# A change to a kernel

A Trainium2 kernel in Tile for eight cores. Each change is traced through the code before it is run; then its result is given, and at the end why.

## The inputs

From the reference program:

~~~python
kernel_name = 'mk_seq_postln_d1_jaxref_r8_28d2cb'
~~~

The reference program's inputs, by name, type and shape, before any split over the cores:

~~~text
L0_attn_x: bfloat16 [4, 1024, 128]
L0_attn_W_Q: bfloat16 [128, 128]
L0_attn_W_K: bfloat16 [128, 128]
L0_attn_W_V: bfloat16 [128, 128]
L0_attn_W_O: bfloat16 [128, 128]
L0_ffn_Wg: bfloat16 [128, 8]
L0_ffn_bg: bfloat16 [8]
L0_ffn_W1: bfloat16 [8, 128, 512]
L0_ffn_b1: bfloat16 [8, 512]
L0_ffn_W2: bfloat16 [8, 512, 128]
L0_ffn_b2: bfloat16 [8, 128]
~~~

## The kernel

This version passes the check below.

~~~python
import numpy as np
from contextlib import ExitStack
from concourse import bass, mybir
from concourse.masks import make_identity
BF = mybir.dt.bfloat16
F32 = mybir.dt.float32
A = mybir.AluOpType
F = mybir.ActivationFunctionType
AX = mybir.AxisListType
B, S, D, H, DK, E, HID = 4, 1024, 128, 16, 8, 8, 512
NQ = 512
NP = 3
SC = 1.0 / float(np.sqrt(8.0))
def input_shard_spec():
    return {"L0_attn_x": (("core_a", "core_b"), None, None)}
def _bf16(a):
    import ml_dtypes
    return np.ascontiguousarray(a.astype(np.float32)).astype(ml_dtypes.bfloat16)
def _tables():
    theta = 1.0 / 10000.0 ** (np.arange(0, DK, 2, dtype=np.float32) / DK)
    ang = np.arange(S, dtype=np.float32)[None, :] * theta.astype(np.float32)[:, None]
    cos, sin = np.cos(ang), np.sin(ang)
    cos8 = np.concatenate([cos, cos], 0)
    sin8 = np.concatenate([-sin, sin], 0)
    ktab = np.tile(np.concatenate([cos8, cos8, sin8, sin8], 0), (4, 1))
    qfull = np.tile(np.concatenate([cos8, sin8, cos8, sin8], 0), (4, 1))
    per = np.zeros((2, 128, NQ + 64), np.float32)
    rowid = np.zeros((2, 128, 4), np.float32)
    for p in range(2):
        q = np.arange(NQ)
        rows = 2 * q + p
        per[p, :, :256] = qfull[:, rows[:256]]
        per[p, :, 256:320] = rows[None, :64] >= np.arange(128)[:, None]
        per[p, :, 320:] = qfull[:, rows[256:]]
        rowid[p] = rows.reshape(4, 128).T
    return _bf16(ktab), _bf16(per), rowid
class K:
    pass
def kernel(tc, ins, outs):
    nc = tc.nc
    x = ins["L0_attn_x"]
    out = outs[0]
    ktab_np, per_np, rowid_np = _tables()
    ktab_d = nc.inline_tensor(ktab_np, name="ktab")
    per_d = nc.inline_tensor(per_np, name="pertab")
    rowid_d = nc.inline_tensor(rowid_np, name="rowidtab")
    st = ExitStack()
    with st:
        cp = st.enter_context(tc.sbuf_pool(name="const", bufs=1))
        wp = st.enter_context(tc.sbuf_pool(name="work", bufs=3))
        pa = st.enter_context(tc.psum_pool(name="pacc", bufs=2))
        pp = st.enter_context(tc.psum_pool(name="ps", bufs=3))
        cache = {}
        def acc_tile(shape, dt, name):
            return pa.tile(shape, dt, name=name, tag="acc")
        def ct(shape, dt, name):
            if name not in cache:
                cache[name] = cp.tile(shape, dt, name=name)
            return cache[name]
        ET = mybir.EngineType
        pro = ExitStack()
        pro.enter_context(tc.manual_schedule(engines={ET.PE, ET.DVE, ET.Activation, ET.Pool, ET.SP}))
        ident = cp.tile([128, 128], BF, name="ident")
        make_identity(nc, ident[:])
        zt = cp.tile([128, 2], BF, name="zt")
        nc.vector.memset(zt[:], 0.0)
        zp = acc_tile([2, 2], F32, "zp")
        nc.tensor.matmul(zp[:], lhsT=zt[:], rhs=zt[:], start=True, stop=True)
        par_pe = nc.tensor.partition_id() % 2
        for _ in range(58):
            nc.tensor.matmul(zp[:], lhsT=zt[:], rhs=zt[:], start=True, stop=True)
        wqk = cp.tile([128, 2, D], BF, name="wqk")
        xT = cp.tile([128, S], BF, name="xT")
        ktab = cp.tile([128, S], BF, name="ktabs")
        per = cp.tile([128, NQ + 64], BF, name="per")
        wvT = cp.tile([128, 128], BF, name="wvT")
        woT = cp.tile([128, 128], BF, name="woT")
        nc.scalar.dma_start(wqk[:, 0, :], ins["L0_attn_W_Q"][:, :])
        nc.scalar.dma_start(wqk[:, 1, :], ins["L0_attn_W_K"][:, :])
        xk = cp.tile([128, 8, D], BF, name="xk")
        xkv = x[0].rearrange("(t s) d -> s t d", s=128)
        nc.sync.dma_start(xk[:, 0:4, :], xkv[:, 0:4, :])
        pid = nc.sync.partition_id()
        par = pid % 2
        nc.sync.dma_start(per[:, 0:320], per_d[bass.ds(par, 1), :, 0:320].rearrange("o a b -> (o a) b"))
        nc.scalar.dma_start(ktab[:, 0:512], ktab_d[:, 0:512])
        wv = cp.tile([128, D], BF, name="wv")
        nc.sync.dma_start(wv[:], ins["L0_attn_W_V"][:, :])
        nc.sync.dma_start(xk[:, 4:8, :], xkv[:, 4:8, :])
        nc.sync.dma_start(ktab[:, 512:1024], ktab_d[:, 512:1024])
        nc.sync.dma_start(per[:, 320:576], per_d[bass.ds(par, 1), :, 320:576].rearrange("o a b -> (o a) b"))
        wo = cp.tile([128, D], BF, name="wo")
        nc.sync.dma_start(wo[:], ins["L0_attn_W_O"][:, :])
        xq = cp.tile([128, 2, 2, D], BF, name="xq")
        xv = x[0].rearrange("(c k p) d -> p k c d", c=4, p=2)
        nc.sync.dma_start(xq[:].rearrange("k h m d -> k (h m) d"), xv[bass.ds(par, 1)].rearrange("o k h f -> (o k) h f"))
        rowid = cp.tile([128, 4], F32, name="rowid")
        nc.sync.dma_start(rowid[:], rowid_d[bass.ds(par, 1)].rearrange("o a b -> (o a) b"))
        wg = cp.tile([128, E], BF, name="wg")
        nc.sync.dma_start(wg[:], ins["L0_ffn_Wg"][:, :])
        wgr0 = cp.tile([128, E], BF, name="wgr0")
        nc.sync.dma_start(wgr0[:], ins["L0_ffn_Wg"][0:1, :].rearrange("a b -> (a b)").partition_broadcast(128))
        b2 = cp.tile([E, D], BF, name="b2")
        nc.sync.dma_start(b2[:], ins["L0_ffn_b2"][:, :])
        w1 = cp.tile([128, E, HID], BF, name="w1")
        nc.sync.dma_start(w1[:], ins["L0_ffn_W1"][:, :, :].rearrange("e f h -> f e h"))
        w1r0 = cp.tile([128, E, HID], BF, name="w1r0")
        nc.sync.dma_start(w1r0[:], ins["L0_ffn_W1"][:, 0, :].partition_broadcast(128))
        w2 = cp.tile([128, E, 4, D], BF, name="w2")
        nc.sync.dma_start(w2[:], ins["L0_ffn_W2"][:, :, :].rearrange("e (c h) f -> h e c f", h=128))
        pq = cp.tile([128, H, 2, 2, 8], BF, name="pq")
        pk = cp.tile([128, H, 2, 2, 8], BF, name="pk")
        idv = ident[:].rearrange("d (h e) -> d h e", e=8)
        def build_perm(eng, a, b):
            for r in range(2):
                eng.tensor_copy(pq[:, a:b, r, 0, :], idv[:, a:b])
                eng.tensor_copy(pq[:, a:b, r, 1, 0:4], idv[:, a:b, 4:8])
                eng.tensor_copy(pq[:, a:b, r, 1, 4:8], idv[:, a:b, 0:4])
            for r in range(2):
                eng.tensor_copy(pk[:, a:b, 0, r, :], idv[:, a:b])
                eng.tensor_copy(pk[:, a:b, 1, r, 0:4], idv[:, a:b, 4:8])
                eng.tensor_copy(pk[:, a:b, 1, r, 4:8], idv[:, a:b, 0:4])
        build_perm(nc.gpsimd, 8, 16)
        va = cp.tile([128, 8, H, 32], BF, name="va")
        nc.gpsimd.memset(va[:, 0:4], 1.0)
        nc.gpsimd.memset(va[:, 4:8], 1.0)
        onec = cp.tile([128, 1], BF, name="onec")
        nc.gpsimd.memset(onec[:], 1.0)
        epsc = cp.tile([128, 1], F32, name="epsc")
        nc.gpsimd.memset(epsc[:], 1e-5)
        mhalf = cp.tile([128, 2], F32, name="mhalf")
        nc.gpsimd.memset(mhalf[:], -0.5)
        iot = cp.tile([128, 2, E], F32, name="iot")
        nc.gpsimd.iota(iot[:], pattern=[[0, 2], [1, E]], base=0, channel_multiplier=0, allow_small_or_imprecise_dtypes=True)
        mask = per[:, 256:320]
        x1h, x1l = [], []
        for part in range(2):
            th = cp.tile([128, 2, 128], BF, name=f"x1h{part}")
            nc.gpsimd.memset(th[:, :, 0:1], 1.0)
            tl = cp.tile([128, 2, 128], BF, name=f"x1l{part}")
            nc.gpsimd.memset(tl[:, :, 0:1], 0.0)
            x1h.append(th)
            x1l.append(tl)
        wgd = cp.tile([128, E], F32, name="wgd")
        wgh = cp.tile([128, E], BF, name="wgh")
        wgl = cp.tile([128, E], BF, name="wgl")
        nc.gpsimd.tensor_tensor(wgd[:], wg[:], wgr0[:], op=A.subtract)
        nc.gpsimd.tensor_copy(wgh[:], wgd[:])
        nc.gpsimd.tensor_tensor(wgl[:], wgd[:], wgh[:], op=A.subtract)
        nc.gpsimd.dma_start(wgh[0:1], ins["L0_ffn_bg"][:][None, :])
        wqp0 = cp.tile([128, 2, 128], BF, name="wqp0")
        wqpr = cp.tile([128, 2, 384], BF, name="wqpr")
        q2 = cp.tile([128, 4, NQ], BF, name="q2")
        k2 = cp.tile([128, 4, S], BF, name="k2")
        xTq = xT[:].rearrange("d (k p) -> d k p", p=2)
        def pad_mm(ps, a, b):
            for i, pm in enumerate((pq, pk)):
                nc.tensor.matmul(ps[:, i, 0:32 * (b - a)], lhsT=wqk[:, i, :], rhs=pm[:, a:b].rearrange("d h a b e -> d (h a b e)"), start=True, stop=True)
        def pad_g(g):
            w_ = acc_tile([128, 2, 128], F32, f"wps{g}")
            pad_mm(w_, 4 * g, 4 * g + 4)
            nc.vector.tensor_copy(wqpr[:, :, (g - 1) * 128:g * 128], w_[:])
        def xtrans(h):
            ps = acc_tile([128, 4, 128], BF, "xT_ps")
            for t in range(4):
                nc.tensor.transpose(ps[:, t, :], xk[:, 4 * h + t, :], ident[:])
            nc.vector.tensor_copy(xT[:, h * 512:(h + 1) * 512], ps[:].rearrange("d t s -> d (t s)"))
        def wtrans(dst, src, copy):
            ps = acc_tile([128, 128], BF, "wt_ps")
            nc.tensor.transpose(ps[:], src[:], ident[:])
            copy(dst[:], ps[:])
        def wpad(i, g):
            return wqp0[:, i, :] if g == 0 else wqpr[:, i, (g - 1) * 128:g * 128]
        def project_big(g, h):
            ps = pp.tile([128, 2, 512], F32, name="pj", tag="sc", offset=0)
            nc.tensor.matmul(ps[:, 0, 0:256].rearrange("p (k o) -> p k o", o=1), lhsT=wpad(0, g),
                             rhs=xTq[:, 256 * h:256 * h + 256, bass.ds(par_pe, 1)],
                             start=True, stop=True)
            nc.tensor.matmul(ps[:, 1, :], lhsT=wpad(1, g), rhs=xT[:, h * 512:(h + 1) * 512], start=True, stop=True)
            nc.vector.tensor_tensor(q2[:, g, h * 256:(h + 1) * 256], ps[:, 0, 0:256], per[:, h * 320:h * 320 + 256], op=A.mult)
            nc.vector.tensor_tensor(k2[:, g, h * 512:(h + 1) * 512], ps[:, 1, :], ktab[:, h * 512:(h + 1) * 512], op=A.mult)
        def project_k(g, h):
            pk_ = acc_tile([128, 512], F32, "pjk")
            nc.tensor.matmul(pk_[:], lhsT=wpad(1, g), rhs=xT[:, h * 512:(h + 1) * 512], start=True, stop=True)
            nc.vector.tensor_tensor(k2[:, g, h * 512:(h + 1) * 512], pk_[:], ktab[:, h * 512:(h + 1) * 512], op=A.mult)
        def project_q(gs, h):
            n = len(gs)
            pq_ = acc_tile([128, n, 256], F32, "pjq")
            for i, g in enumerate(gs):
                nc.tensor.matmul(pq_[:, i, :].rearrange("p (k o) -> p k o", o=1), lhsT=wpad(0, g),
                                 rhs=xTq[:, 256 * h:256 * h + 256, bass.ds(par_pe, 1)],
                                 start=True, stop=True)
            nc.vector.tensor_tensor(q2[:, gs[0]:gs[0] + n, h * 256:(h + 1) * 256], pq_[:],
                                    per[:, h * 320:h * 320 + 256].unsqueeze(1).broadcast_to([128, n, 256]), op=A.mult)
        def vproj(h, copy):
            ps = acc_tile([128, 4, 128], F32, "pv")
            for t in range(4):
                tt = 4 * h + t
                nc.tensor.matmul(ps[:, t, :], lhsT=xT[:, tt * 128:(tt + 1) * 128], rhs=wvT[:], start=True, stop=True)
            copy(va[:, 4 * h:4 * h + 4, :, 0:8], ps[:].rearrange("s t (h e) -> s t h e", e=8))
        o = cp.tile([128, 4, 128], BF, name="o")
        rz = cp.tile([128, 2, 2, H], F32, name="rz")
        class Acc:
            def __init__(self, part, gp):
                self.t = None
                self.part = part
                self.gp = gp
                self.first = [True] * 4
            def pv(self, rhs, t, g, j, q0, n):
                if self.t is None:
                    self.t = acc_tile([128, 2, 256], F32, f"acc{self.part}{self.gp}")
                nc.tensor.matmul(self.t[32 * j:32 * j + 32, g - 2 * self.gp, q0:q0 + n], lhsT=va[:, t, 4 * g + j, :], rhs=rhs,
                                 start=self.first[j], stop=True, skip_group_check=True)
                self.first[j] = False
            def normalize(self):
                part, gp = self.part, self.gp
                ob = wp.tile([128, 2, 256], BF, name="ob", bufs=2)
                nc.vector.tensor_copy(ob[:], self.t[:])
                yield
                tp_ = acc_tile([128, 2, 2, 4, 32], BF, "ob_ps")
                for c in range(2):
                    for gg in range(2):
                        nc.tensor.transpose(tp_[:, c, gg].rearrange("q j e -> q (j e)"), ob[:, gg, c * 128:(c + 1) * 128], ident[:])
                yield
                rv = rz[:, part, :, 8 * gp:8 * gp + 8]
                tv = tp_[:].rearrange("q c g j e -> q c (g j) e")
                nc.vector.reciprocal(rv, tv[:, :, :, 8])
                nc.vector.tensor_tensor(o[:, 2 * part:2 * part + 2, 64 * gp:64 * gp + 64].rearrange("p c (j e) -> p c j e", e=8),
                                        tv[:, :, :, 0:8], rv.unsqueeze(3).broadcast_to([128, 2, 8, 8]), op=A.mult)
        ahead = []
        def take():
            if not ahead:
                ahead.append([pp.tile([128, 2, 512], F32, name="sc", tag="sc", offset=0) for _ in range(2)])
            return ahead.pop()
        def warm(n):
            if not ahead:
                ahead.append([pp.tile([128, 2, 512], F32, name="sc", tag="sc", offset=0) for _ in range(2)])
            while n > 0:
                nc.tensor.matmul(ahead[0][0][:, 0, 0:min(n, 512)], lhsT=ident[:], rhs=xT[:, 0:min(n, 512)], start=True, stop=True)
                n -= 512
        def pair(acc, g, pieces, masked):
            base = 256 * acc.part
            sc = take()
            for (t, co, qo, n) in pieces:
                for j in range(4):
                    nc.tensor.matmul(sc[j // 2][:, j % 2, co:co + n],
                                     lhsT=k2[32 * j:32 * j + 32, g, t * 128:(t + 1) * 128],
                                     rhs=q2[32 * j:32 * j + 32, g, qo:qo + n],
                                     start=True, stop=True)
            pts, ms = [], []
            for jp in range(2):
                pt = wp.tile([128, 2, 512], BF, name="pt", bufs=10)
                nc.scalar.activation(pt[:], sc[jp][:], F.Exp, scale=SC)
                def msk(pt=pt):
                    v = pt[:].rearrange("p j (a b) -> p j a b", b=128)[:, :, 0:4:3, 0:64]
                    mv = mask.rearrange("p (a b c) -> p a b c", a=1, b=1).broadcast_to([128, 2, 2, 64])
                    (nc.gpsimd if acc.part or g == 1 else nc.vector).tensor_tensor(v, v, mv, op=A.mult)
                pts.append(pt)
                if masked:
                    ms.append(msk)
            def fin():
                for (t, co, qo, n) in pieces:
                    for j in range(4):
                        acc.pv(pts[j // 2][:, j % 2, co:co + n], t, g, j, qo - base, n)
            return ms, fin
        def odd_pair(acc, gp):
            part = acc.part
            sc = take()
            for gg in range(2):
                for i in range(2):
                    t = 4 * part + 2 * i + 1
                    for j in range(4):
                        nc.tensor.matmul(sc[j // 2][:, j % 2, gg * 128 + 64 * i:gg * 128 + 64 * i + 64],
                                         lhsT=k2[32 * j:32 * j + 32, 2 * gp + gg, t * 128:(t + 1) * 128],
                                         rhs=q2[32 * j:32 * j + 32, 2 * gp + gg, 64 * t:64 * t + 64],
                                         start=True, stop=True)
            pts, ms = [], []
            for jp in range(2):
                pt = wp.tile([128, 2, 4, 64], BF, name="pto", bufs=4)
                nc.scalar.activation(pt[:], sc[jp][:, :, 0:256].rearrange("p j (i c) -> p j i c", i=4), F.Exp, scale=SC)
                def msk(pt=pt):
                    mv = mask.rearrange("p (a b c) -> p a b c", a=1, b=1).broadcast_to([128, 2, 4, 64])
                    (nc.gpsimd if part or gp == 0 else nc.vector).tensor_tensor(pt[:], pt[:], mv, op=A.mult)
                pts.append(pt)
                ms.append(msk)
            def fin():
                for gg in range(2):
                    for i in range(2):
                        t = 4 * part + 2 * i + 1
                        for j in range(4):
                            acc.pv(pts[j // 2][:, j % 2, 2 * gg + i, :], t, 2 * gp + gg, j, 64 * t - 256 * part, 64)
            return ms, fin
        UA = [(0, 0, 0, 256), (1, 256, 128, 128), (2, 384, 128, 128)]
        UB = [[(0, 0, 256, 256), (1, 256, 256, 256)],
              [(2, 0, 256, 256), (3, 256, 256, 256)],
              [(4, 0, 256, 256), (5, 256, 384, 128), (6, 384, 384, 128)]]
        pvs_ = []
        def step(res):
            ms, f = res
            pvs_.append((ms, f))
        def drain(n):
            while len(pvs_) > n:
                ms, f = pvs_.pop(0)
                f()
        def emit_masks(hold=0):
            for ms, _ in pvs_[:len(pvs_) - hold]:
                while ms:
                    ms.pop(0)()
        def run(gen, n=99):
            for _ in range(n):
                if next(gen, StopIteration) is StopIteration:
                    break
        accs = {(p, gp): Acc(p, gp) for p in range(2) for gp in range(2)}
        def prep_w1(a, b):
            for e in range(a, b):
                nc.gpsimd.tensor_tensor(w1[:, e], w1[:, e], w1r0[:, e], op=A.subtract)
            if b == E:
                nc.gpsimd.dma_start(w1[0:1], ins["L0_ffn_b1"][:, :][None, :, :])
        def big_mm(g, h):
            ps = pp.tile([128, 2, 512], F32, name="pj", tag="sc", offset=0)
            nc.tensor.matmul(ps[:, 0, 0:256].rearrange("p (k o) -> p k o", o=1), lhsT=wpad(0, g),
                             rhs=xTq[:, 256 * h:256 * h + 256, bass.ds(par_pe, 1)],
                             start=True, stop=True)
            nc.tensor.matmul(ps[:, 1, :], lhsT=wpad(1, g), rhs=xT[:, h * 512:(h + 1) * 512], start=True, stop=True)
            return ps
        def big_mul(ps, g, h):
            nc.vector.tensor_tensor(q2[:, g, h * 256:(h + 1) * 256], ps[:, 0, 0:256], per[:, h * 320:h * 320 + 256], op=A.mult)
            nc.vector.tensor_tensor(k2[:, g, h * 512:(h + 1) * 512], ps[:, 1, :], ktab[:, h * 512:(h + 1) * 512], op=A.mult)
        build_perm(nc.vector, 0, 8)
        xtrans(0)
        w0 = acc_tile([128, 2, 128], F32, "wps0")
        pad_mm(w0, 0, 4)
        nc.scalar.copy(wqp0[:], w0[:])
        w1_ = acc_tile([128, 2, 128], F32, "wps1")
        pad_mm(w1_, 4, 8)
        nc.scalar.copy(wqpr[:, :, 0:128], w1_[:])
        pjq0 = pp.tile([128, 2, 512], F32, name="pjq0", tag="sc", offset=0)
        nc.tensor.matmul(pjq0[:, 0, 0:256].rearrange("p (k o) -> p k o", o=1), lhsT=wpad(0, 0),
                         rhs=xTq[:, 0:256, bass.ds(par_pe, 1)], start=True, stop=True)
        pjk0 = pp.tile([128, 2, 512], F32, name="pjk0", tag="sc", offset=0)
        nc.tensor.matmul(pjk0[:, 0, :], lhsT=wpad(1, 0), rhs=xT[:, 0:512], start=True, stop=True)
        nc.vector.tensor_tensor(q2[:, 0, 0:256], pjq0[:, 0, 0:256], per[:, 0:256], op=A.mult)
        for a_ in (0, 256):
            nc.vector.tensor_tensor(k2[:, 0, a_:a_ + 256], pjk0[:, 0, a_:a_ + 256], ktab[:, a_:a_ + 256], op=A.mult)
        pj1 = big_mm(1, 0)
        step(pair(accs[0, 0], 0, UA, True))
        big_mul(pj1, 1, 0)
        pad_g(2)
        emit_masks()
        step(pair(accs[0, 0], 1, UA, True))
        project_q([2], 0)
        project_k(2, 0)
        pad_g(3)
        emit_masks()
        pro.close()
        attm = ExitStack()
        st.enter_context(tc.manual_schedule(engines={ET.Activation}))
        st.enter_context(tc.manual_schedule(engines={ET.PE}))
        attv = ExitStack()
        attv.enter_context(tc.manual_schedule(engines={ET.Pool, ET.DVE}))
        steps = [("odd", 0, 0), (0, 2, 0), (0, 3, 0), ("odd", 0, 1),
                 (1, 0, 0), (1, 0, 1), (1, 1, 0), (1, 1, 1), (1, 0, 2), (1, 1, 2), ("odd", 1, 0),
                 (1, 2, 0), (1, 2, 1), (1, 2, 2), (1, 3, 2), ("odd", 1, 1), (1, 3, 0), (1, 3, 1)]
        def do_step(i):
            a, g, u = steps[i - 2]
            if a == "odd":
                step(odd_pair(accs[g, u], u))
            elif a == 0:
                step(pair(accs[0, g // 2], g, UA, True))
            else:
                step(pair(accs[1, g // 2], g, UB[u], u == 2))
            emit_masks(1)
        T = [K(), K()]
        T[0].eng, T[1].eng = nc.gpsimd, nc.gpsimd
        def lnstats(src, nm, ms=(0, 1)):
            stt = ct([128, 2, 6], F32, f"st{nm}")
            mv = ct([128, 2, 2], F32, f"mv{nm}")
            rs = ct([128, 2], F32, f"rs{nm}")
            a, b = ms[0], ms[-1] + 1
            for m in ms:
                nc.vector.bn_stats(stt[:, m, :], src[:, m, :])
            for m in ms:
                nc.vector.bn_aggr(mv[:, m, :], stt[:, m, :])
            nc.vector.tensor_scalar(rs[:, a:b], mv[:, a:b, 1], 1e-5, None, op0=A.add)
            nc.gpsimd.tensor_tensor(rs[:, a:b], rs[:, a:b], mhalf[:, a:b], op=A.pow)
            return mv, rs
        def post(part):
            k = T[part]
            n = str(part)
            k.ac = ct([128, 2, 128], F32, "ac" + n)
            k.live = set()
            oT_ps = acc_tile([128, 2, 128], BF, "oT_ps")
            for c in range(2):
                nc.tensor.transpose(oT_ps[:, c, :], o[:, 2 * part + c, :], ident[:])
            oT = ct([128, 256], BF, "oT" + n)
            nc.vector.tensor_copy(oT[:], oT_ps[:].rearrange("p c q -> p (c q)"))
            yield
            oTv = oT[:].rearrange("e (m k) -> e m k", m=2)
            y_ps = acc_tile([128, 2, 128], F32, "y_ps")
            for m in range(2):
                nc.tensor.matmul(y_ps[:, m, :], lhsT=oTv[:, m, :], rhs=woT[:], start=True, stop=True)
            xr = ct([128, 2, 128], F32, "xr" + n)
            nc.vector.tensor_tensor(xr[:], y_ps[:], xq[:, part], op=A.add)
            mv, rs = lnstats(xr, "a" + n)
            yield
            xh, xl = x1h[part], x1l[part]
            for m in range(2):
                nc.vector.tensor_scalar(xh[:, m, 1:128], xr[:, m, 1:128], mv[:, m, 0:1], rs[:, m:m + 1], op0=A.subtract, op1=A.mult)
            yield
            xT_ps = acc_tile([128, 1, 2, 128], BF, "xlT_ps")
            k.xf = ct([128, 2, 2, 128], BF, "xf" + n)
            for m in range(2):
                nc.tensor.transpose(xT_ps[:, 0, m, :], xh[:, m, :], ident[:])
            nc.vector.tensor_copy(k.xf[:, 0], xT_ps[:, 0])
            yield
            k.x1 = ct([128, 2, 128], F32, "x1" + n)
            for m in range(2):
                k.eng.tensor_scalar(k.x1[:, m, :], xr[:, m, :], mv[:, m, 0:1], rs[:, m:m + 1], op0=A.subtract, op1=A.mult)
            k.eng.tensor_tensor(xl[:, :, 1:128], k.x1[:, :, 1:128], xh[:, :, 1:128], op=A.subtract)
            yield
            xL_ps = acc_tile([128, 2, 128], BF, "xL_ps")
            for m in range(2):
                nc.tensor.transpose(xL_ps[:, m, :], xl[:, m, :], ident[:])
            nc.vector.tensor_copy(k.xf[:, 1], xL_ps[:])
            yield
            lg_ps = acc_tile([128, 2, E], F32, "lg_ps")
            for m in range(2):
                nc.tensor.matmul(lg_ps[:, m, :], lhsT=k.xf[:, 0, m, :], rhs=wgh[:], start=True, stop=False)
                nc.tensor.matmul(lg_ps[:, m, :], lhsT=k.xf[:, 0, m, :], rhs=wgl[:], start=False, stop=False)
                nc.tensor.matmul(lg_ps[:, m, :], lhsT=k.xf[:, 1, m, :], rhs=wgh[:], start=False, stop=True)
            lg = ct([128, 2, E], F32, "lg" + n)
            nc.vector.tensor_copy(lg[:], lg_ps[:])
            mx = ct([128, 2, 8], F32, "mx" + n)
            ix = ct([128, 2, 8], mybir.dt.uint32, "ix" + n)
            for m in range(2):
                nc.vector.max(mx[:, m, :], lg[:, m, :])
            ex = ct([128, 2, E], F32, "exl" + n)
            th = ct([128, 2, E], F32, "th" + n)
            nc.vector.tensor_tensor(ex[:], lg[:], mx[:, :, 0:1].broadcast_to([128, 2, E]), op=A.subtract)
            yield
            nc.scalar.activation(th[:], ex[:], F.Tanh, scale=0.5)
            for m in range(2):
                nc.vector.max_index(ix[:, m, :], mx[:, m, :], lg[:, m, :])
            ixf = ct([128, 2, 2], F32, "ixf" + n)
            nc.vector.tensor_copy(ixf[:], ix[:, :, 0:2])
            m0 = ct([128, 2, E], F32, "m0" + n)
            m1 = ct([128, 2, E], F32, "m1" + n)
            nc.vector.tensor_tensor(m0[:], iot[:], ixf[:, :, 0:1].broadcast_to([128, 2, E]), op=A.is_equal)
            nc.vector.tensor_tensor(m1[:], iot[:], ixf[:, :, 1:2].broadcast_to([128, 2, E]), op=A.is_equal)
            nc.vector.tensor_tensor(m0[:], m0[:], m1[:], op=A.add)
            nc.vector.tensor_scalar(m1[:], m0[:], 1e-8, None, op0=A.add)
            yield
            nc.vector.tensor_scalar(ex[:], th[:], -1.0, 1.0, op0=A.mult, op1=A.add)
            nc.vector.reciprocal(ex[:], ex[:])
            nc.vector.scalar_tensor_tensor(ex[:], th[:], 1.0, ex[:], op0=A.add, op1=A.mult)
            nc.vector.tensor_tensor(m1[:], m1[:], ex[:], op=A.mult)
            den = ct([128, 2], F32, "den" + n)
            nc.vector.tensor_reduce(den[:], m1[:], op=A.add, axis=AX.X)
            nc.vector.tensor_tensor(m0[:], m0[:], ex[:], op=A.mult)
            yield
            nc.vector.reciprocal(den[:], den[:])
            k.sel = ct([128, 2, E], F32, "sel" + n)
            nc.vector.tensor_tensor(k.sel[:], m0[:], den[:].unsqueeze(2).broadcast_to([128, 2, E]), op=A.mult)
            selb = ct([128, 2, E], BF, "selb" + n)
            nc.vector.tensor_copy(selb[:], k.sel[:])
            yield
            sT_ps = acc_tile([E, 2, 128], BF, "sT_ps")
            for m in range(2):
                nc.tensor.transpose(sT_ps[:, m, :], selb[:, m, :], ident[:])
            sT = ct([E, 2, 128], BF, "sT" + n)
            nc.vector.tensor_copy(sT[:], sT_ps[:])
            yield
            bb_ps = acc_tile([128, 2, 128], F32, "bb_ps")
            for m in range(2):
                nc.tensor.matmul(bb_ps[:, m, :], lhsT=sT[:, m, :], rhs=b2[:], start=True, stop=True)
            nc.vector.tensor_tensor(k.ac[:], bb_ps[:], (k.ac if k.live else k.x1)[:], op=A.add)
            k.live = {0, 1}
        hsA = cp.tile([128, NP, 4, 256], F32, name="hsA")
        half = [0]
        def w1_half():
            e, b = divmod(half[0], 2)
            half[0] += 1
            w = e + 1
            ps = acc_tile([128, 2, 256], F32, "hh")
            xf2 = T[0].xf[:, 0].rearrange("f m k -> f (m k)")
            for c in range(2):
                nc.tensor.matmul(ps[:, c, :], lhsT=w1[:, w, (2 * b + c) * 128:(2 * b + c + 1) * 128], rhs=xf2, start=True, stop=True)
            nc.vector.tensor_copy(hsA[:, e, 2 * b:2 * b + 2, :], ps[:])
        post0 = post(0)
        n00 = accs[0, 0].normalize()
        n01 = accs[0, 1].normalize()
        n10 = accs[1, 0].normalize()
        p0 = lambda n=1: run(post0, n)
        wt_o = lambda: wtrans(woT, wo, nc.vector.tensor_copy)
        pre = {
            5: [lambda: run(n00)],
            8: [lambda: run(n01)],
            9: [p0],
            10: [p0],
            11: [lambda: project_k(2, 1)],
            13: [w1_half],
            14: [w1_half],
            15: [lambda: run(n10)],
            16: [w1_half],
            17: [w1_half],
            18: [p0, w1_half],
            19: [p0, w1_half],
        }
        keep = {4: 2, 5: 3, 6: 3}
        hooks = {
            2: [lambda: project_q([3], 0), lambda: project_k(3, 0)],
            3: [lambda: wtrans(wvT, wv, nc.vector.tensor_copy), lambda: vproj(0, nc.vector.tensor_copy), lambda: xtrans(1)],
            5: [wt_o],
            4: [lambda: run(n00, 1), lambda: project_q([0, 1], 1)],
            6: [lambda: project_q([2, 3], 1), lambda: warm(256)],
            7: [lambda: run(n01, 1), lambda: project_k(0, 1), lambda: warm(512)],
            8: [lambda: vproj(1, nc.vector.tensor_copy), lambda: warm(512)],
            9: [lambda: project_k(1, 1), lambda: warm(256)],
            10: [lambda: project_k(3, 1), lambda: warm(384)],
            11: [p0, lambda: warm(512)],
            12: [p0, lambda: warm(256)],
            13: [lambda: warm(512)],
            14: [lambda: run(n10, 1), p0, lambda: warm(512)],
            15: [lambda: warm(768)],
            16: [lambda: warm(256)],
            17: [lambda: warm(256)],
            18: [lambda: warm(128)],
        }
        for i in range(2, 20):
            do_step(i)
            for f in pre.get(i, ()):
                f()
            if i >= 4:
                drain(keep.get(i, 2))
            for f in hooks.get(i, ()):
                f()
            if 5 <= i < 9:
                prep_w1(2 * i - 10, 2 * i - 8)
        ov = out[:, :, :].rearrange("b (h m k p) d -> h m k b (p d)", h=2, m=2, p=2)
        def wsl(w, e, c):
            if isinstance(e, int):
                return w[:, e, c, :] if w is w2 else w[:, e, c]
            v = w[:, bass.ds(e, 1)]
            return v[:, 0, c, :] if w is w2 else v[:, 0, c]
        class Hps:
            def __init__(self):
                self.t = pp.tile([128, 2, 512], F32, name="hps", tag="hps", offset=4096, bufs=2)
            def __getitem__(self, k):
                v = self.t[:].rearrange("p b (c q) -> p (b c) q", q=256)
                return v if k == slice(None) else v[k]
        def new_hps():
            return Hps()
        def w1_mm(part, e, ps=None):
            xf2 = T[part].xf[:, 0].rearrange("f m k -> f (m k)")
            if ps is None:
                ps = new_hps()
            for c in range(4):
                nc.tensor.matmul(ps[:, c, :], lhsT=wsl(w1, e, slice(c * 128, (c + 1) * 128)), rhs=xf2, start=True, stop=True)
            return ps
        def gelu_half(ps, hT, m):
            nc.scalar.activation(hT[:, :, m * 128:(m + 1) * 128], ps[:, :, m * 128:(m + 1) * 128] if not isinstance(ps, Hps) else ps[:][:, :, m * 128:(m + 1) * 128], F.Gelu_apprx_tanh)
        def gelu(ps, hT=None):
            if hT is None:
                hT = wp.tile([128, 4, 256], BF, name="hT", bufs=8)
            nc.scalar.activation(hT[:], ps[:], F.Gelu_apprx_tanh)
            return hT
        def w2_pe(part, e, hT, ms=(0, 1), yo=None):
            for m in ms:
                for c in range(4):
                    nc.tensor.matmul(yo[:, m, 0:128], lhsT=hT[:, c, m * 128:(m + 1) * 128], rhs=wsl(w2, e, c), start=(c == 0), stop=(c == 3))
            return yo
        def w2_acc(part, e, yo, ms=(0, 1)):
            k = T[part]
            for m in ms:
                nc.vector.scalar_tensor_tensor(k.ac[:, m, :], yo[:, m, 0:128], (k.sel[:, m, e:e + 1] if isinstance(e, int) else k.sel[:, m, bass.ds(e, 1)]),
                                               (k.ac if m in k.live else k.x1)[:, m, :], op0=A.mult, op1=A.add)
                k.live.add(m)
        def w2_mm(part, e, hT, ms=(0, 1)):
            w2_acc(part, e, w2_pe(part, e, hT, ms), ms)
        evs = {}
        for part in range(2):
            for m in range(2):
                evs[part, m] = cp.tile([128, 8, 128], BF, name=f"ev{part}{m}")
        fin = [cp.tile([128, 2, 128], BF, name=f"fin{p}") for p in range(2)]
        def stats0():
            return lnstats(T[0].ac, "b0")
        def final0(mv, rs):
            for m in range(2):
                nc.gpsimd.tensor_scalar(fin[0][:, m, :], T[0].ac[:, m, :], mv[:, m, 0:1], rs[:, m:m + 1], op0=A.subtract, op1=A.mult)
        def final1(yo):
            src = T[1].ac
            stt = ct([128, 2, 6], F32, "stf")
            mv = ct([128, 2, 2], F32, "mvf")
            sd = ct([128, 2], F32, "sdf")
            for m in range(2):
                w2_acc(1, 7, yo[m], (m,))
            for m in range(2):
                nc.vector.bn_stats(stt[:, m, :], src[:, m, :])
            for m in range(2):
                nc.vector.bn_aggr(mv[:, m, :], stt[:, m, :])
                nc.scalar.activation(sd[:, m:m + 1], mv[:, m, 1:2], F.Sqrt, bias=epsc[:])
            for m in range(2):
                nc.vector.reciprocal(sd[:, m:m + 1], sd[:, m:m + 1])
                nc.vector.tensor_scalar(fin[1][:, m, :], src[:, m, :], mv[:, m, 0:1], sd[:, m:m + 1], op0=A.subtract, op1=A.mult)
        def send(part, fin):
            e0, e1 = evs[part, 0], evs[part, 1]
            with tc.collective(replica_groups=[list(range(8))], shared_outs=[e0[:], e1[:]], sems=2) as cc:
                for m, ev in enumerate((e0, e1)):
                    cc.remote_dma_broadcast_einops(ev[:], fin[:, m, :], remote_sem=cc.sems[m], repeat="R p f -> S p R f")
                for m, ev in enumerate((e0, e1)):
                    cc.wait_inc(cc.sems[m], 16, acquire=[ev[:]])
            for m, ev in enumerate((e0, e1)):
                nc.sync.dma_start(ov[part, m], ev[:].rearrange("k (b p) d -> k b (p d)", p=2))
        def slow_attention():
            kid = hsA[:, 0].rearrange("p c q -> p (c q)")
            nc.gpsimd.iota(kid[:], pattern=[[1, S]], base=0, channel_multiplier=0, allow_small_or_imprecise_dtypes=True)
            k2x = ct([32, H, S], BF, "k2x")
            q2x = ct([32, H, NQ], BF, "q2x")
            k2v = k2x[:].rearrange("r (g j) s -> r g j s", j=4)
            q2v = q2x[:].rearrange("r (g j) s -> r g j s", j=4)
            for j in range(4):
                nc.sync.dma_start(k2v[:, :, j, :], k2[32 * j:32 * j + 32, :, :])
                nc.sync.dma_start(q2v[:, :, j, :], q2[32 * j:32 * j + 32, :, :])
            mb = hsA[:, 1].rearrange("p c q -> p (c q)")
            ssb = hsA[:, 2].rearrange("p c q -> p (c q)")
            pb = ct([128, S], BF, "pb")
            ptb = ct([128, 8, 128], BF, "ptb")
            vh = ct([128, 8, 9], BF, "vh")
            nm = ct([128, 1], F32, "nm")
            rr = ct([128, 1], F32, "rr")
            with tc.For_i(0, H, 1) as h:
                nc.vector.tensor_copy(vh[:], va[:, :, bass.ds(h, 1), 0:9].rearrange("p t o e -> p t (o e)"))
                with tc.For_i(0, 4, 1) as c:
                    nc.vector.tensor_scalar(mb[:], kid[:], rowid[:, bass.ds(c, 1)], -3.0e38, op0=A.is_gt, op1=A.mult)
                    for k0 in range(0, S, 512):
                        sps = acc_tile([128, 512], F32, "s_ps")
                        nc.tensor.matmul(sps[:], lhsT=q2x[:, bass.ds(h, 1), bass.ds(c * 128, 128)].rearrange("r o q -> r (o q)"),
                                         rhs=k2x[:, bass.ds(h, 1), k0:k0 + 512].rearrange("r o q -> r (o q)"), start=True, stop=True)
                        nc.vector.tensor_tensor(ssb[:, k0:k0 + 512], sps[:], mb[:, k0:k0 + 512], op=A.add)
                    nc.vector.tensor_reduce(nm[:], ssb[:], op=A.max, axis=AX.X)
                    nc.vector.tensor_scalar(nm[:], nm[:], -SC, None, op0=A.mult)
                    nc.scalar.activation(pb[:], ssb[:], F.Exp, bias=nm[:], scale=SC)
                    tps = acc_tile([128, 8, 128], BF, "t_ps")
                    for t in range(8):
                        nc.tensor.transpose(tps[:, t, :], pb[:, t * 128:(t + 1) * 128], ident[:])
                    nc.vector.tensor_copy(ptb[:], tps[:])
                    pvs = acc_tile([128, 9], F32, "pv_ps")
                    for t in range(8):
                        nc.tensor.matmul(pvs[:], lhsT=ptb[:, t, :], rhs=vh[:, t, :], start=(t == 0), stop=(t == 7))
                    nc.vector.reciprocal(rr[:], pvs[:, 8:9])
                    nc.vector.tensor_scalar(o[:, bass.ds(c, 1), bass.ds(8 * h, 8)].rearrange("p o e -> p (o e)"), pvs[:, 0:8], rr[:], None, op0=A.mult)
        flag = cp.tile([1, 1], mybir.dt.int32, name="flag")
        def check_flag():
            rzf = rz[:].rearrange("p a c h -> p (a c h)")
            ok1 = cp.tile([128, 64], BF, name="ok1")
            ok2 = cp.tile([128, 64], BF, name="ok2")
            nc.vector.tensor_scalar(ok1[:], rzf, 1e-30, None, op0=A.is_ge)
            nc.vector.scalar_tensor_tensor(ok2[:], rzf, 1e20, ok1[:], op0=A.is_le, op1=A.mult)
            yield
            cps = acc_tile([1, 64], F32, "cnt_ps")
            nc.tensor.matmul(cps[:], lhsT=onec[:], rhs=ok2[:], start=True, stop=True)
            cf = cp.tile([1, 1], F32, name="cntf")
            nc.vector.tensor_reduce(cf[:], cps[:], op=A.add, axis=AX.X)
            nc.vector.tensor_copy(flag[:], cf[:])
        hp, hT = {}, {}
        order = [(p, e) for p in range(2) for e in range(E)]
        done = [0]
        def ensure_w1(i):
            if i < 16 and order[i] not in hp:
                hp[order[i]] = w1_mm(*order[i])
        def w2_to(n):
            while done[0] < min(n, 16):
                k = order[done[0]]
                w2_mm(k[0], k[1], hT[k])
                done[0] += 1
        def fast(gen, n=99):
            with tc.high_priority():
                run(gen, n)
        for e in range(NP):
            hp[0, e + 1] = hsA[:, e]
        n11 = accs[1, 1].normalize()
        emit_masks()
        drain(1)
        run(post0, 1)
        ensure_w1(4)
        drain(0)
        def yo_tile():
            return pp.tile([128, 4, 128], F32, name="yo", tag="yo", offset=0, bufs=2)
        y0 = [yo_tile()[:].rearrange("p (c a) d -> p c (a d)", c=2) for h in range(2)]
        for h in range(2):
            for c in range(2):
                nc.tensor.matmul(y0[h][:, c, :], lhsT=wsl(w1, 0, slice((2 * h + c) * 128, (2 * h + c + 1) * 128)),
                                 rhs=T[0].xf[:, 0].rearrange("f m k -> f (m k)"), start=True, stop=True)
        run(n11, 1)
        attv.close()
        dm = ExitStack()
        dm.enter_context(tc.manual_schedule(engines={ET.DVE}))
        run(post0, 1)
        hT[0, 0] = wp.tile([128, 4, 256], BF, name="hT", bufs=8)
        for h in range(2):
            nc.scalar.activation(hT[0, 0][:, 2 * h:2 * h + 2, :], y0[h], F.Gelu_apprx_tanh)
        ensure_w1(5)
        chk = check_flag()
        post1 = post(1)
        run(n11)
        NG, ND = 4, 3
        yos, banks = [], {}
        p1 = lambda: run(post1, 1)
        p0 = lambda: run(post0, 1)
        def w2x(i):
            k = order[i]
            b = i // 2
            if b not in banks:
                banks[b] = acc_tile([128, 4, 128], F32, "yoa") if b in (2, 6) else yo_tile()
            yos.append(banks[b][:, 2 * (i % 2):2 * (i % 2) + 2, :])
            w2_pe(k[0], k[1], hT[k], yo=yos[i])
        def accx(i):
            k = order[i]
            w2_acc(k[0], k[1], yos[i])
        def gx(i):
            hT[order[i]] = gelu(hp[order[i]])
        gx(1)
        p1()
        w2x(0)
        run(chk, 1)
        p0()
        gx(2)
        p1()
        w2x(1)
        accx(0)
        accx(1)
        gx(3)
        w2x(2)
        gx(4)
        w2x(3)
        p1()
        p0()
        ensure_w1(6)
        p1()
        run(chk)
        dm.close()
        p1()
        gx(5)
        ensure_w1(7)
        accx(2)
        accx(3)
        w2x(4)
        gx(6)
        ensure_w1(8)
        gx(7)
        ensure_w1(9)
        w2x(5)
        fast(post1, 1)
        accx(4)
        accx(5)
        with tc.high_priority():
            _, (count,) = nc.values_load_multi_w_load_instructions(flag[:], engines=[ET.PE, ET.DVE, ET.Activation, ET.Pool, ET.SP], min_val=0, max_val=8192, bass_reorder=False)
        gx(8)
        ensure_w1(10)
        fast(post1, 1)
        w2x(6)
        run(post0)
        gx(9)
        tc.mark_branch_hint_location("guard", hint="LikelyTaken")
        ensure_w1(11)
        w2x(7)
        accx(6)
        accx(7)
        gx(10)
        ensure_w1(12)
        w2x(8)
        w2x(9)
        gx(11)
        fast(post1, 3)
        w2x(10)
        with tc.If(count < 8192, label="guard"):
            slow_attention()
            run(post(0))
            run(post(1), 10)
            scratch = new_hps()
            hx = wp.tile([128, 4, 256], BF, name="hT", bufs=8)
            with tc.For_i(0, E, 1) as e:
                w1_mm(0, e, scratch)
                gelu(scratch, hx)
                w2_acc(0, e, w2_pe(0, e, hx, yo=yos[8]))
            for e in range(NG):
                w1_mm(1, e, scratch)
                gelu(scratch, hx if e < ND else hT[1, e])
                if e < ND:
                    w2_pe(1, e, hx, yo=yos[8 + e])
            w1_mm(1, NG, hp[1, NG])
        ensure_w1(13)
        gx(12)
        w2x(11)
        p1()
        accx(8)
        accx(9)
        accx(10)
        accx(11)
        final0(*stats0())
        send(0, fin[0])
        gx(13)
        ensure_w1(14)
        p1()
        w2x(12)
        gx(14)
        ensure_w1(15)
        w2x(13)
        accx(12)
        accx(13)
        w2x(14)
        accx(14)
        hT[1, 7] = wp.tile([128, 4, 256], BF, name="hT", bufs=8)
        for m in range(2):
            gelu_half(hp[1, 7], hT[1, 7], m)
        with tc.manual_schedule(engines={ET.DVE}):
            final1([w2_pe(1, 7, hT[1, 7], (0,), yo=acc_tile([128, 4, 128], F32, "yoa")),
                    w2_pe(1, 7, hT[1, 7], (1,), yo=yo_tile())])
        send(1, fin[1])
~~~

## The check

Each version is built for the chip and then run in the instruction-level simulator with its race detector on. The run must end, and the outputs must be finite and agree with the reference within bounds. A version can fail by a data race, a semaphore race, a deadlock, NaN or inf, wrong values, a read of memory that it has not written, or a refusal by the build. The simulator fills memory that was never written with NaN and refuses most reads of bytes that still belong to an earlier tile. Tile gives a tile its slot at its first write; tiles of one tag take their slots in the order in which the code first writes them, while other ready work may be reordered; a deadlock over slots is found when the kernel is built. The race detector takes semaphore waits and drains, with what follows from them, as order. Queue order serves between TensorE's matmuls and transposes, except in the row-tile case below; on another engine it does not order a compute instruction's write after an earlier compute instruction's read, whatever the distance. It also counts as data races, when nothing orders them, two engines on one PSUM bank and 32-partition quadrant, reads included; two matmuls from different row tiles of one tiling mode into one bank and quadrant; and two Pool instructions in which different Q7 cores both read or both write the same 16 partitions, the cores being counted from each operand's start partition. A wait on an engine's compute instruction covers its earlier compute instructions. Most reads of SBUF or PSUM bytes last written under another tensor's name are refused, padding included.

## Change 1, to the kernel above

~~~diff
--- before.py
+++ after.py
@@ -703,7 +703,7 @@
         chk = check_flag()
         post1 = post(1)
         run(n11)
-        NG, ND = 4, 3
+        NG, ND = 5, 2
         yos, banks = [], {}
         p1 = lambda: run(post1, 1)
         p0 = lambda: run(post0, 1)
@@ -758,21 +758,23 @@
         gx(8)
         ensure_w1(10)
         fast(post1, 1)
-        w2x(6)
-        run(post0)
         gx(9)
         tc.mark_branch_hint_location("guard", hint="LikelyTaken")
         ensure_w1(11)
+        w2x(6)
+        run(post0)
+        gx(10)
+        ensure_w1(12)
         w2x(7)
         accx(6)
         accx(7)
-        gx(10)
-        ensure_w1(12)
+        gx(11)
+        fast(post1, 3)
+        ensure_w1(13)
+        gx(12)
+        ensure_w1(14)
         w2x(8)
         w2x(9)
-        gx(11)
-        fast(post1, 3)
-        w2x(10)
         with tc.If(count < 8192, label="guard"):
             slow_attention()
             run(post(0))
@@ -788,23 +790,22 @@
                 gelu(scratch, hx if e < ND else hT[1, e])
                 if e < ND:
                     w2_pe(1, e, hx, yo=yos[8 + e])
-            w1_mm(1, NG, hp[1, NG])
-        ensure_w1(13)
-        gx(12)
+            for e in (NG, NG + 1):
+                w1_mm(1, e, hp[1, e])
+        gx(13)
+        w2x(10)
+        fast(post1, 1)
         w2x(11)
-        p1()
         accx(8)
         accx(9)
+        final0(*stats0())
+        send(0, fin[0])
         accx(10)
         accx(11)
-        final0(*stats0())
-        send(0, fin[0])
-        gx(13)
-        ensure_w1(14)
+        gx(14)
+        ensure_w1(15)
         p1()
         w2x(12)
-        gx(14)
-        ensure_w1(15)
         w2x(13)
         accx(12)
         accx(13)
~~~

### Trace

1. The diff, hunk by hunk.
 - `NG, ND = 5, 2`: loop bound and split in the guarded block. It decides which `hT[1, e]` and `yos[8 + e]` are rewritten.
 - Before the `If`: `w2x(6)` and `run(post0)` move after `ensure_w1(11)`. `gx(10)`, `ensure_w1(12)`, `gx(11)` and `fast(post1, 3)` come earlier. `ensure_w1(13)`, `gx(12)`, `ensure_w1(14)` are new there, and `w2x(10)` leaves. Tags `hps`, `hT`, `yo` and `acc` are touched.
 - Inside the `If`: `w1_mm` is repeated into `hp[1, 5]` and `hp[1, 6]` instead of `hp[1, 4]`.
 - After it: `gx(13)`, `w2x(10)`, `fast(post1, 1)`, `w2x(11)`, with `final0`/`send` ahead of `accx(10)`, and `gx(14)`, `ensure_w1(15)` ahead of `p1()`.

2. Do the guarded indices match? `order[i]` for i = 8..15 is (1, i-8). Ahead of the `If`, gelu has run to i = 12, so `hT[1,0..4]` exist. The loop `range(NG)` covers e = 0..4: e = 0, 1 go through `hx` into `yos[8]`, `yos[9]`, and e = 2, 3, 4 rewrite `hT[1,2..4]`. `w2x(8)` and `w2x(9)` have made those two `yos` entries. `hp[1,5]` and `hp[1,6]` are indices 13 and 14, both made. Logical coverage is complete.

3. Does `post1` still line up? Its pieces before the `If`: five `p1()`, then `fast` of 1, 1 and 3, making 10, matching `run(post(1), 10)`. The eleventh is now `fast(post1, 1)` after the `If`, and the twelfth is the later `p1()`. No generator piece is lost.

4. Do the `yo` slots hold? `bufs=2`, 2048 bytes each. Bank 3 (i = 6, 7) and bank 4 (i = 8, 9) follow banks 0 and 1, which `accx(0)` to `accx(3)` drain. Bank 5 is now first written by `w2x(10)` after the `If`; `accx(6)`, `accx(7)` have by then read bank 3. Fewer are live at the guard than before.

5. Do the `hT` slots hold? `bufs=8`. At the guard `hT[1,2]`, `hT[1,3]` and `hT[1,4]` still await their w2, plus `hx`. Four of eight is enough.

6. Do the `hps` slots hold? `Hps` asks for `tag="hps", offset=4096, bufs=2`, each tile 2*512*4 = 4096 bytes, two slots ending at 12288. That agrees with three `sc` slots of 4096 in the same pool; with two 2048-byte `acc` banks the 16 KiB is full, so no third slot exists. Run by hand, with slots A and B:
 - i = 4 takes A and i = 5 takes B; each later i takes the slot of i-2 after `gx(i-2)`.
 - `gx(9)`, `ensure_w1(11)`: B. `gx(10)`, `ensure_w1(12)`: A. `gx(11)`, `ensure_w1(13)`: B. `gx(12)`, `ensure_w1(14)`: A.
 - At `with tc.If(...)` both slots are occupied: B by 13, A by 14. Their readers `gx(13)` and `gx(14)` both stand after the `If`.

7. Who else takes `hps`? In the block, `scratch = new_hps()` makes a further tile of this tag, first written by `w1_mm(0, e, scratch)`. It needs A or B. In the old order, before the guard, only 12 was live (`gx(11)` had freed the other slot), so `scratch` had room. Now there is none.

8. Could a slot be released earlier? A release depends on all accessors of a tile. For 13 these include `w1_mm(1, e, hp[1, e])` inside the block, after `scratch`, and `gx(13)` beyond it. Activation and PE are under `manual_schedule`, so `gx(13)` cannot move ahead, and instructions outside an `If` cannot interleave with it. Thus `scratch` waits on a release that waits on code behind `scratch`. The branch being rarely taken does not help: allocation happens at build.

9. Remaining places: `final0` ahead of `accx(10)` touches part 0 only, whose `accx(0..7)` are complete. `w2x(6)` and `run(post0)` after `ensure_w1(11)` keep their producers ahead. `ensure_w1(15)` follows `gx(13)`, so that would have had a slot.

10. Weighed: index bookkeeping, `yo`, `hT` and generator counts close. The two-slot `hps` tag has three tiles demanded at the guard, 13, 14 and `scratch`, with the releases behind the request. This is certain on every schedule, and is expected to appear as a slot deadlock when the kernel is built.

Verdict before the run: it deadlocks (chance of passing: 4 in 100).

### Result

The version deadlocked.

~~~text
concourse.bass_interp.DeadlockException: Deadlock detected!
Tile hps_1620 (needed by I-1622, BassTileLoopBlock from kernel.py::784) is waiting for a slot of tag 'hps' (without tag= or offset=, a tile's tag is its name) of pool 'ps' (bufs=2); all of that tag's slots are held by hps_1400, hps_1407.
If the tiles on a line above must be live at the same time, raise bufs= for their tag or give some of them another tag.
If tiles on the same bytes must be live at the same time, give one of them other bytes, for example with offset= or a larger ring window.
Core 0, ins I-1649, InstMatmult from kernel.py::558 deadlocked waiting for instruction I-1638, InstActivation from kernel.py::565 to complete in instruction I-1649
Core 0, ins I-1649, InstMatmult from kernel.py::558 deadlocked waiting for instruction I-1634, InstMatmult from kernel.py::558 to start in instruction I-1649
Core 0, ins I-1649, InstMatmult from kernel.py::558 deadlocked waiting for instruction I-1636, InstMatmult from kernel.py::558 to start in instruction I-1649
Core 0, ins I-1649, InstMatmult from kernel.py::558 deadlocked waiting for instruction I-1622, BassTileLoopBlock from kernel.py::784 to start in instruction I-1649
Core 0, ins I-1650, InstMatmult from kernel.py::558 deadlocked waiting for instruction I-1638, InstActivation from kernel.py::565 to complete in instruction I-1650
Core 0, ins I-1650, InstMatmult from kernel.py::558 deadlocked waiting for instruction I-1635, InstMatmult fro
~~~

## Trying a fix

Steps 6 to 8 found this: `hps_1620`, needed by loop block I-1622, is `scratch`; the holders `hps_1400` and `hps_1407` are likely `hp[1, 5]` and `hp[1, 6]`. The repair must need no third tile. Reusing `hp[1, NG]`, recomputed after its scratch use, keeps the new order.

~~~diff
--- before.py
+++ after.py
@@ -780,5 +780,5 @@
             run(post(0))
             run(post(1), 10)
-            scratch = new_hps()
+            scratch = hp[1, NG]
             hx = wp.tile([128, 4, 256], BF, name="hT", bufs=8)
             with tc.For_i(0, E, 1) as e:
~~~

The guarded block now requests no `hps` slot, so tiles 13 and 14 can wait for `gx(13)` and `gx(14)`. The last scratch reader precedes `w1_mm(1, e, hp[1, e])`, which restores index 5. The risk is a hidden second fault, in the dependencies of a tile written before, inside and read after the `If`, or in the moved tail. The old code already treated `hp[1, 4]` and `yos[8]` alike, and `hT`, `yo` and `acc` counts close, so passing is likely. Chance of passing: 87 in 100.

The patched version passed the check.

The run confirms that the build no longer stalls and that the check passes; the patched version was not run on a chip. The result does not show whether the guarded arm was executed, and no moved line was tested alone. The patch cures the fault and keeps the whole reordering. It gives up little: in the arm, the rewrite of `hp[1, 5]` waits for the last `gelu(scratch, ...)`.

## Why change 1 failed

Tile releases a slot only after all accessors of its tile, and instructions outside an `If` cannot interleave with those inside. A tile first written inside therefore needs a slot that is free at entry or freed by code of the block itself. The kernel before the change had run `gx(11)` and kept only index 12 unread at the guard, which left one of the two `hps` slots for `scratch`.

On a chip. The build stops while the instructions are being ordered, so no program exists and nothing reaches a chip.

The trace in hindsight. The forecast was right, and by the real cause: steps 6 to 8 decided it, and they hold. Recounted: indices 4 to 14 alternate over two slots; the pieces of `post1` come to five `p1()` plus 1, 1 and 3, ten in all; three 4096-byte and two 2048-byte slots make 16 KiB. The patched version keeps the reordering and passes, so the `yo`, `hT` and generator counts raised no second fault in the check.

To carry over. When a software pipeline is made deeper across a conditional block, count, for each tag, the tiles written before the block that the block, or code that cannot move ahead of it, still accesses, and add the most tiles that are live only inside the block at one time; the sum must not exceed `bufs`, even for a branch that is rarely taken.
